# A change to a kernel

A Trainium2 kernel in raw Bass for eight cores. Each change is traced through the code before it is run; then its result is given, and at the end why.

## The inputs

From the reference program:

~~~python
kernel_name = 'mk_sandwich_d1_jaxref_1024_83c07e'
def setup_inputs(seed: int = 0):
    np.random.seed(seed)
    _w = jnp.asarray
    def _L0_attn_setup():
        import jax, jax.numpy as jnp
        import numpy as np
        D_MODEL = 1024
        NUM_HEADS = 16
        WINDOW = 128
        DISP = WINDOW // 2
        SHIFTED = True
        NEG = -9000000000000000.0
        def _create_mask(w):
            m = np.ones((w, w), dtype=np.float32)
            m[:DISP, -DISP:] = 0.0
            m[-DISP:, :DISP] = 0.0
            return jnp.asarray(m)
        key = jax.random.key(seed)
        ks = jax.random.split(key, 5)
        b, s, d = (4, 8192, D_MODEL)
        sc = 1.0 / np.sqrt(d)
        return {'x': jax.random.normal(ks[0], (b, s, d), jnp.float32), 'w_qkv': jax.random.normal(ks[1], (d, 3 * d), jnp.float32) * sc, 'b_qkv': jax.random.normal(ks[2], (3 * d,), jnp.float32) * 0.02, 'w_o': jax.random.normal(ks[3], (d, d), jnp.float32) * sc, 'b_o': jax.random.normal(ks[4], (d,), jnp.float32) * 0.02}
    _L0_attn_in = _L0_attn_setup()
    def _L0_ffn_setup():
        import jax, jax.numpy as jnp
        import numpy as np
        B, S, D = (2, 2048, 1024)
        I = 512
        E = 16
        TOP_K = 2
        def _mlp(x, wg, wu, wd):
            return jnp.einsum('bsi,id->bsd', jax.nn.silu(x @ wg) * (x @ wu), wd)
        key = jax.random.key(seed)
        ks = jax.random.split(key, 10)
        sc_d = 1.0 / np.sqrt(D)
        sc_i = 1.0 / np.sqrt(I)
        return {'x': jax.random.normal(ks[0], (B, S, D), dtype=jnp.float32), 'gate_w': jax.random.normal(ks[1], (D, E), dtype=jnp.float32) * sc_d, 'gate_b': jnp.zeros((E,), dtype=jnp.float32), 'shared_wg': jax.random.normal(ks[2], (D, I), dtype=jnp.float32) * sc_d, 'shared_wu': jax.random.normal(ks[3], (D, I), dtype=jnp.float32) * sc_d, 'shared_wd': jax.random.normal(ks[4], (I, D), dtype=jnp.float32) * sc_i, 'experts_wg': jax.random.normal(ks[5], (E, D, I), dtype=jnp.float32) * sc_d, 'experts_wu': jax.random.normal(ks[6], (E, D, I), dtype=jnp.float32) * sc_d, 'experts_wd': jax.random.normal(ks[7], (E, I, D), dtype=jnp.float32) * sc_i}
    _L0_ffn_in = _L0_ffn_setup()
    _d = {
        "L0_attn_x": _L0_attn_in["x"],
        "L0_attn_w_qkv": _L0_attn_in["w_qkv"],
        "L0_attn_b_qkv": _L0_attn_in["b_qkv"],
        "L0_attn_w_o": _L0_attn_in["w_o"],
        "L0_attn_b_o": _L0_attn_in["b_o"],
        "L0_ffn_gate_w": _L0_ffn_in["gate_w"],
        "L0_ffn_gate_b": _L0_ffn_in["gate_b"],
        "L0_ffn_shared_wg": _L0_ffn_in["shared_wg"],
        "L0_ffn_shared_wu": _L0_ffn_in["shared_wu"],
        "L0_ffn_shared_wd": _L0_ffn_in["shared_wd"],
        "L0_ffn_experts_wg": _L0_ffn_in["experts_wg"],
        "L0_ffn_experts_wu": _L0_ffn_in["experts_wu"],
        "L0_ffn_experts_wd": _L0_ffn_in["experts_wd"],
    }
    _x0 = _d["L0_attn_x"]
    _d["L0_attn_x"] = jax.random.normal(jax.random.fold_in(jax.random.key(seed), 1), (8, 4096, 1024), dtype=_x0.dtype)
    del _x0
    return _d
~~~

## The kernel

This version passes the check below. Parts that the changes do not touch are left out, as marked.

~~~python
from contextlib import ExitStack
import numpy as np
import concourse.bass as bass
import concourse.mybir as mybir
F32 = mybir.dt.float32
HALF = mybir.dt.float16
I32 = mybir.dt.int32
U8 = mybir.dt.uint8
NPHALF = np.float16
AF = mybir.ActivationFunctionType
ALU = mybir.AluOpType
AX = mybir.AxisListType
D = 1024
NE = 16
DI = 512
NQ = 2
ST = 128 * NQ
NSEG = 2 * NQ
NSLOT = 4
NCH = 24
NX = 7
GB = 4
C_REV, C_THR, C_LOW, C_J, C_P = 0, 16, 48, 304, 384
NCF = 385
NJ = 80
NOH = 6
SH_SLOT = (NE + 1) % NSLOT
NYB = 5
def build(ntok):
    nc = bass.Bass("TRN2", target_bir_lowering=False)
    NT = ntok // 128
    NG = NT // NQ
    NTILE = 2 * NT + NE - 1
    NSTEP = NTILE - NSLOT + 1
    NSH = NT
    xh = nc.dram_tensor("x", [ntok, D], F32, kind="ExternalInput")
    wqkv = nc.dram_tensor("wqkv", [D, 3 * D], F32, kind="ExternalInput")
    wo = nc.dram_tensor("wo", [D, D], F32, kind="ExternalInput")
    gatew = nc.dram_tensor("gatew", [D, NE], F32, kind="ExternalInput")
    swg = nc.dram_tensor("swg", [D, DI], F32, kind="ExternalInput")
    swu = nc.dram_tensor("swu", [D, DI], F32, kind="ExternalInput")
    swd = nc.dram_tensor("swd", [DI, D], F32, kind="ExternalInput")
    ewg = nc.dram_tensor("ewg", [NE, D, DI], F32, kind="ExternalInput")
    ewu = nc.dram_tensor("ewu", [NE, D, DI], F32, kind="ExternalInput")
    ewd = nc.dram_tensor("ewd", [NE, DI, D], F32, kind="ExternalInput")
    bqk = nc.dram_tensor("bqk", [128, 16], F32, kind="ExternalInput")
    bvcol = nc.dram_tensor("bvcol", [128, 8], F32, kind="ExternalInput")
    borow = nc.dram_tensor("borow", [1, D], F32, kind="ExternalInput")
    gbrow = nc.dram_tensor("gbrow", [1, NE], F32, kind="ExternalInput")
    consth = nc.dram_tensor("consth", [128, 512], HALF, kind="ExternalInput")
    constf = nc.dram_tensor("constf", [128, NCF], F32, kind="ExternalInput")
    outh = nc.dram_tensor("out", [ntok, D], F32, kind="ExternalOutput")
    x2h = nc.dram_tensor("x2h", [ntok, D], F32)
    z2h = nc.dram_tensor("z2h", [ntok, D], HALF)
    yh = nc.dram_tensor("yh", [NTILE * 128, D], F32)
    scr = nc.dram_tensor("scr", [NE + 1, 128, NCH * 512], HALF)
# ... lines 57 to 61 left out
    def sb(name, shape, dt, stack=ctx):
        return stack.enter_context(nc.sbuf_tensor(name, shape, dt))
    def sem(name):
        return ctx.enter_context(nc.semaphore(name))
# ... lines 66 to 104 left out
    wqkv_sb = sb("wqkv_sb", [128, 8, 3 * D], HALF, ctx_a)
    wo_sb = sb("wo_sb", [128, 8, D], HALF, ctx_a)
    xr = sb("xr", [128, NX, D], F32, ctx_a)
    z1_tm = sb("z1_tm", [128, 2, D], HALF, ctx_a)
    z1_fm = sb("z1_fm", [128, 8, ST], HALF, ctx_a)
    qf = sb("qf", [128, 8, ST], HALF, ctx_a)
    kf = sb("kf", [128, 8, ST], HALF, ctx_a)
    vt = sb("vt", [128, NQ, D], HALF, ctx_a)
    of = sb("of", [128, 8, ST], HALF, ctx_a)
    ctx_f = ExitStack()
    bobf = sb("bobf", [128, D], F32, ctx_f)
# ... lines 116 to 118 left out
    psb = sb("psb", [128, 2, 512], HALF, ctx_a)
    pts = sb("pts", [128, 2, 512], HALF, ctx_a)
    bvm = sb("bvm", [128, 8, 128], HALF, ctx_a)
    bobs = sb("bobs", [128, D], HALF, ctx_a)
    esel = sb("esel", [128, 128], HALF, ctx_a)
    gatew_sb = sb("gatew_sb", [128, 8, NE], HALF, ctx_a)
    bqk_sb = sb("bqk_sb", [128, 16], F32, ctx_a)
# ... lines 126 to 168 left out
    psa = ctx.enter_context(nc.psum_tensor("PSA", [128, 8, 512], F32))
    PS = psa.ap()
    PSH = psa.ap().bitcast(HALF)
    s_cst = sem("s_cst")
    s_bias = sem("s_bias")
    s_wqkv = sem("s_wqkv")
    s_wo_ld = sem("s_wo_ld")
    s_gw = sem("s_gw")
    s_conv0 = sem("s_conv0")
    s_conv1 = sem("s_conv1")
    s_x = [sem(f"s_xld{i}") for i in range(NX)]
    s_x2st = [sem(f"s_x2st{i}") for i in range(4)]
    s_z2st = [sem("s_z2st0"), sem("s_z2st1")]
    s_w0 = [sem(f"s_w0_{i}") for i in range(NSLOT)]
    s_wl = [sem(f"s_wl{i}") for i in range(NSLOT)]
    s_zg = [sem(f"s_zg{i}") for i in range(4)]
    s_cvs = sem("s_cvs")
    s_shw = sem("s_shw")
    s_yst = [sem(f"s_yst{i}") for i in range(3)]
    s_y1 = [sem(f"s_y1_{i}") for i in range(NYB)]
    s_y2 = [sem(f"s_y2_{i}") for i in range(NYB)]
    s_x2l = [sem(f"s_x2l{i}") for i in range(3)]
    s_ost = [sem("s_ost0"), sem("s_ost1")]
    s_tr1 = sem("s_tr1")
    s_qk = sem("s_qk")
    s_v = sem("s_v")
    s_s = sem("s_s")
    s_pt = sem("s_pt")
    s_pv = sem("s_pv")
    s_wo = sem("s_wo")
    s_tr2 = sem("s_tr2")
    s_gate = sem("s_gate")
    s_bmm = sem("s_bmm")
    s_rank = sem("s_rank")
    s_ix = sem("s_ix")
    s_zt = sem("s_zt")
    s_up = sem("s_up")
    s_ht = sem("s_ht")
    s_dn0 = sem("s_dn0")
    s_dn = sem("s_dn")
    s_su = sem("s_su")
    s_sd = sem("s_sd")
    s_qkev = sem("s_qkev")
    s_exp = sem("s_exp")
    s_of = sem("s_of")
    s_ge = sem("s_ge")
    s_z1 = sem("s_z1")
    s_z1fm = sem("s_z1fm")
    s_vev = sem("s_vev")
    s_t2 = sem("s_t2")
    s_gl = sem("s_gl")
    s_z2 = sem("s_z2")
    s_yfm = sem("s_yfm")
    s_gs = sem("s_gs")
    s_ya = sem("s_ya")
# ... lines 224 to 227 left out
    s_bvm = sem("s_bvm")
    s_bob = sem("s_bob")
    s_sub = sem("s_sub")
    s_p = sem("s_p")
    s_ptev = sem("s_ptev")
    s_x2 = sem("s_x2")
    s_glb = sem("s_glb")
    s_cnt = sem("s_cnt")
# ... lines 236 to 250 left out
    def kpf(s):
        return s.rearrange("(k p) f -> p k f", p=128)
    def flat(t):
        return t.rearrange("p a b -> p (a b)")
    def rows(dram, t, n):
        return dram[128 * t:128 * (t + n), :].rearrange("(q p) d -> p q d", p=128)
    def n_of(j, ring):
        return j // ring + 1
    def prog_gpsimd(gp):
        gp.memset(epsc[:, :], 1e-5).then_inc(s_eps, 1)
        for h in range(4):
            gp.dma_start(out=wqkv_sb[:, 2 * h:2 * h + 2, :],
                         in_=wq_r[:, 2 * h:2 * h + 2, :]).then_inc(s_wqkv, 16)
        gp.dma_start(out=wo_sb[:, :, :], in_=kpf(wo)).then_inc(s_wo_ld, 16)
        gp.dma_start(out=gatew_sb[:, :, :], in_=kpf(gatew)).then_inc(s_gw, 16)
        gp.memset(bobs[:, :], 0.0)
        gp.memset(esel[:, :], 0.0)
        gp.drain()
        gp.memset(esel[0:1, :], 1.0)
        gp.memset(esel[32:33, :], 1.0).then_inc(s_sel, 1)
        gp.dma_start(out=scr[NE][:, 0:4096].rearrange("p (k f) -> p k f", f=512),
                     in_=kpf(swg)).then_inc(s_cvs, 16)
# ... lines 273 to 276 left out
        for e in range(NE):
            s_conv = s_conv0 if e < NSLOT - 1 else s_conv1
            if e >= 1:
                gp.wait_ge(s_x2, NQ * e)
            gp.dma_start(out=scr[e][:, 0:4096].rearrange("p (k f) -> p k f", f=512),
                         in_=kpf(ewg[e])).then_inc(s_conv, 16)
# ... lines 283 to 306 left out
    def prog_sync(sp):
        def load_x(t):
            sp.dma_start(out=xr[:, t % NX, :], in_=xh[128 * t:128 * (t + 1), :]
                         ).then_inc(s_x[t % NX], 16)
# ... lines 311 to 323 left out
        for t in range(NT):
            if t == NT - NQ:
                sp.wait_ge(s_cvs, 48)
                sp.wait_ge(s_v, 4 * NG)
                sp.dma_start(out=wslot[:, 0, :].bitcast(HALF), in_=scr[NE]).then_inc(s_shw, 16)
                sp.wait_ge(s_conv0, 16 * 3 * (NSLOT - 1))
                sp.dma_start(out=wslot[:, 1, :].bitcast(HALF), in_=scr[0]).then_inc(s_w0[0], 16)
            sp.wait_ge(s_x2, t + 1)
            sp.dma_start(out=x2h[128 * t:128 * (t + 1), :], in_=xr[:, t % NX, :]
                         ).then_inc(s_x2st[t % 4], 16)
# ... lines 334 to 336 left out
            if t + NX < NT:
                sp.wait_ge(s_x2st[t % 4], 16 * n_of(t, 4))
                load_x(t + NX)
        sp.wait_ge(s_wo, NT)
        for r in range(4):
            sp.wait_ge(s_x2st[r], 16 * (NT // 4))
# ... lines 343 to 370 left out
        def load_x2(t):
            sp.dma_start(out=x2b[:, t % 3, :], in_=x2h[128 * t:128 * (t + 1), :]
                         ).then_inc(s_x2l[t % 3], 16)
# ... lines 374 to 383 left out
    def prog_tensor(pe):
        def mm8(out, lhs, rhs):
            last = None
            for kc in range(8):
                last = pe.matmul(out, lhs(kc), rhs(kc), start=(kc == 0), stop=(kc == 7))
            return last
        def z1_tr(g, q):
            t = NQ * g + q
            pe.wait_ge(s_z1, t + 1)
            if g == 0 and q == 0:
                pe.wait_ge(s_cst, 32)
            if q == 0 and g >= 2:
                pe.wait_ge(s_yfm, NQ * (g - 2))
                pe.wait_ge(s_ptev, 4 * (g - 1))
            elif q == 0 and g == 1:
                pe.wait_ge(s_z1fm, 2)
            else:
                pe.wait_ge(s_z1fm, t)
            for c in range(8):
                last = pe.transpose(PSH[:, 4, 128 * c:128 * c + 128],
                                    z1_tm[:, t % 2, 128 * c:128 * c + 128], ids)
            last.then_inc(s_tr1, 1)
        def qk(g, c):
            if c == 0:
                pe.wait_ge(s_z1fm, NQ * (g + 1))
            if c >= 2:
                pe.wait_ge(s_qkev, 16 * g + 2 * c - 2)
            elif g >= 1:
                pe.wait_ge(s_vev, 4 * (g - 1) + 3 + c)
            for which in range(2):
                off = 1024 * which + 128 * c
                last = mm8(PS[:, c % 2, ST * which:ST * which + ST],
                           lambda kc: wqkv_sb[:, kc, off:off + 128], lambda kc: z1_fm[:, kc, :])
            last.then_inc(s_qk, 1)
        def v_half(g, vi):
            q, half = vi // 2, vi % 2
            if vi < 2:
                pe.wait_ge(s_qkev, 16 * g + 14 + 2 * vi)
            else:
                pe.wait_ge(s_vev, 4 * g + vi - 1)
            mm8(PS[:, vi % 2, :], lambda kc: z1_fm[:, kc, 128 * q:128 * q + 128],
                lambda kc: wqkv_sb[:, kc, 2048 + 512 * half:2048 + 512 * half + 512]
                ).then_inc(s_v, 1)
        def scores(g, p):
            pe.wait_ge(s_qkev, 16 * g + 4 * p + 4)
            if 4 * g + p >= 2:
                pe.wait_ge(s_sub, 4 * g + p - 1)
            b = 2 + p % 2
            for ci in range(2):
                c = 2 * p + ci
                for s in range(NSEG):
                    o = ST * ci + 64 * s
                    pe.matmul(PS[0:64, b, o:o + 64],
                              qf[0:64, c, 64 * s:64 * s + 64], kf[0:64, c, 64 * s:64 * s + 64],
                              start=True, stop=True, tile_position=(0, 0))
                    last = pe.matmul(PS[64:128, b, o:o + 64],
                                     qf[64:128, c, 64 * s:64 * s + 64],
                                     kf[64:128, c, 64 * s:64 * s + 64],
                                     start=True, stop=True, tile_position=(64, 64))
            last.then_inc(s_s, 1)
        def p_tr(g, p):
            pe.wait_ge(s_p, 4 * g + p + 1)
            if p == 0:
                if g + 1 < NG:
                    pe.wait_ge(s_z1fm, NQ * (g + 2))
                else:
                    pe.wait_ge(s_yfm, NQ * (g - 1))
                    pe.wait_ge(s_ptev, 4 * g)
            elif p < 3 or g == 0:
                pe.wait_ge(s_ptev, 4 * g + p)
            else:
                pe.wait_ge(s_yfm, NQ * (g - 1) + 1)
            for blk in range(4):
                last = pe.transpose(PSH[:, 4, 128 * blk:128 * blk + 128],
                                    psb[:, p % 2, 128 * blk:128 * blk + 128], ids)
            last.then_inc(s_pt, 1)
        def pv(g, p):
            pe.wait_ge(s_ptev, 4 * g + p + 1)
            if p == 0:
                pe.wait_ge(s_vev, 4 * (g + 1))
            if 4 * g + p >= 1:
                pe.wait_ge(s_of, 4 * g + p)
            for parity in range(2):
                pe.drain()
                for ci in range(2):
                    c = 2 * p + ci
                    for s in range(parity, NSEG, 2):
                        tq = s // 2
                        for hp in range(2):
                            last = pe.matmul(
                                PS[64 * hp:64 * hp + 64, 5, ST * ci + 64 * s:ST * ci + 64 * s + 64],
                                vt[64 * parity:64 * parity + 64, tq,
                                   128 * c + 64 * hp:128 * c + 64 * hp + 64],
                                pts[64 * parity:64 * parity + 64, p % 2,
                                    ST * ci + 128 * tq + 64 * hp:ST * ci + 128 * tq + 64 * hp + 64],
                                start=True, stop=True, tile_position=(64 * parity, 64 * hp))
            last.then_inc(s_pv, 1)
            pe.drain()
        def out_proj(t):
            g, q = t // NQ, t % NQ
            pe.wait_ge(s_of, 4 * (g + 1))
            if t == 0:
                pe.wait_ge(s_bob, 1)
            else:
                pe.wait_ge(s_x2, t)
            if q == 0 and g >= 1:
                pe.wait_ge(s_gl, g)
            for jh in range(2):
                pe.matmul(PS[:, 6 + jh, :], esel[:, :], bobs[:, 512 * jh:512 * jh + 512],
                          start=True, stop=False)
                for c in range(8):
                    last = pe.matmul(PS[:, 6 + jh, :], of[:, c, 128 * q:128 * q + 128],
                                     wo_sb[:, c, 512 * jh:512 * jh + 512], start=False,
                                     stop=(c == 7))
            last.then_inc(s_wo, 1)
        def z2_tr(t):
            pe.wait_ge(s_z2, t + 1)
            g, q = t // NQ, t % NQ
            if g + 1 < NG:
                pe.wait_ge(s_ptev, 4 * (g + 1) + 3 + q)
            elif q == 0:
                pe.wait_ge(s_ptev, 4 * NG)
                pe.wait_ge(s_yfm, t)
            else:
                pe.wait_ge(s_yfm, t)
            for c in range(8):
                last = pe.transpose(PSH[:, 4, 128 * c:128 * c + 128],
                                    z2_tm[:, t % 2, 128 * c:128 * c + 128], ids)
            last.then_inc(s_tr2, 1)
        def gate(g):
            pe.wait_ge(s_yfm, NQ * (g + 1))
            pe.wait_ge(s_x2, NQ * (g + 1))
            if g == 0:
                pe.wait_ge(s_gw, 16)
            for q in range(NQ):
                t = NQ * g + q
                last = mm8(PS[:, 6, NE * q:NE * q + NE],
                           lambda kc: z2_fm[:, kc, 128 * t:128 * t + 128],
                           lambda kc: gatew_sb[:, kc, :])
            last.then_inc(s_gate, 1)
        z1_tr(0, 0)
        z1_tr(0, 1)
        pe.wait_ge(s_wqkv, 64)
        for c in range(8):
            qk(0, c)
        for vi in range(4):
            v_half(0, vi)
        for i in range(NG + 1):
            now, nxt, prv = i < NG, i + 1 < NG, i >= 1
            if now:
                scores(i, 0)
            if nxt:
                z1_tr(i + 1, 0)
            if prv:
                out_proj(NQ * (i - 1))
            if nxt:
                z1_tr(i + 1, 1)
            if now:
                scores(i, 1)
            if nxt:
                qk(i + 1, 0)
                qk(i + 1, 1)
            if now:
                p_tr(i, 0)
                scores(i, 2)
            if prv:
                out_proj(NQ * (i - 1) + 1)
            if now:
                pv(i, 0)
            if nxt:
                qk(i + 1, 2)
                qk(i + 1, 3)
            if now:
                p_tr(i, 1)
                scores(i, 3)
                pv(i, 1)
            if nxt:
                qk(i + 1, 4)
            if now:
                p_tr(i, 2)
            if nxt:
                qk(i + 1, 5)
            if now:
                pv(i, 2)
            if prv:
                z2_tr(NQ * (i - 1))
            if nxt:
                qk(i + 1, 6)
            if now:
                p_tr(i, 3)
            if nxt:
                qk(i + 1, 7)
            if now:
                pv(i, 3)
            if nxt:
                v_half(i + 1, 0)
            if prv:
                z2_tr(NQ * (i - 1) + 1)
            if nxt:
                v_half(i + 1, 1)
                v_half(i + 1, 2)
            if prv:
                gate(i - 1)
            if nxt:
                v_half(i + 1, 3)
            if i == 0:
                pe.wait_ge(s_bvm, 1)
                pe.wait_ge(s_wo_ld, 16)
                for jh in range(2):
                    last = mm8(PS[:, 6 + jh, :], lambda c: bvm[:, c, :],
                               lambda c: wo_sb[:, c, 512 * jh:512 * jh + 512])
                last.then_inc(s_bmm, 1)
        def shared_up(gi):
            sg, i = gi // 4, gi % 4
            if gi >= 2:
                pe.wait_ge(s_sh, gi - 1)
            for which in range(2):
                base = 8192 * which + 256 * i
                last = mm8(PS[:, 2 + 2 * (gi % 2) + which, :],
                           lambda k: wslot[:, 0, base + 1024 * k:base + 1024 * k + 256].bitcast(HALF),
                           lambda k: z2_fm[:, k, 512 * sg:512 * sg + 512])
            last.then_inc(s_su, 1)
        pe.wait_ge(s_shw, 16)
        pe.wait_ge(s_yfm, NT)
        pe.wait_ge(s_sub, 4 * NG)
        pe.wait_ge(s_of, 4 * NG)
        shared_up(0)
        pe.wait_ge(s_cnt, NG // GB)
        pe.wait_ge(s_vev, 4 * NG)
        pe.matmul(PS[:, 0, :], ustr, flat(cnt[:, :, :]), start=True, stop=False)
        pe.matmul(PS[:, 0, :], ones, flat(cum[:, 0:NT, :]), start=False, stop=True)
        pe.matmul(PS[:, 1, 0:NE], ones, cum[:, NT, :], start=True, stop=True).then_inc(s_rank, 1)
        shared_up(1)
        for gi in range(2, NSH):
# ... lines 618 to 625 left out
        def z_tr(j):
            pe.wait_ge(s_zg[j % 4], 16 * n_of(j, 4))
            if j >= 1:
                pe.wait_ge(s_zfm, j)
            else:
                pe.wait_ge(s_sh, NSH)
            for c in range(8):
                last = pe.transpose(PSH[:, 0, 128 * c:128 * c + 128],
                                    zt[:, j % 4, 128 * c:128 * c + 128], ids)
            last.then_inc(s_zt, 1)
        def weights_of(j):
            pe.reg_load(r_slot, t_slot[0:1, j:j + 1])
            return pe.snap(r_slot, min_val=0, max_val=NSLOT - 1)
        def chunk(v_slot, i):
            ch = wslot[:, bass.ds(v_slot, 1), 1024 * i:1024 * (i + 1)]
            return ch.rearrange("p a f -> p (a f)").bitcast(HALF)
        def address_of(mm):
            return bass.RegisterHandle(mm.ins.ins[0].regref, pe.engine)
        def up(j, v_slot):
            pe.wait_ge(s_zfm, j + 1)
            if j < NSLOT:
                for s in range(j + 1):
                    pe.wait_ge(s_w0[s], 16)
            else:
                pe.wait_ge(s_wl[(j - NSLOT) % NSLOT], 16 * n_of(j - NSLOT, NSLOT))
            if j >= 2:
# ... lines 652 to 662 left out
        def h_tr(j):
            pe.wait_ge(s_h, j + 1)
            if j >= 1:
                pe.wait_ge(s_hfm, j)
            for i in range(4):
                last = pe.transpose(PSH[:, 1, 128 * i:128 * i + 128],
                                    hb[:, j % 2, 128 * i:128 * i + 128], ids)
            last.then_inc(s_ht, 1)
        def down(j, v_slot):
            pe.wait_ge(s_hfm, j + 1)
            if j >= 1:
                pe.wait_ge(s_yd, j)
                pe.wait_ge(s_ya, j)
            else:
                pe.wait_ge(s_idx, 1)
            for half in range(2):
                for i in range(4):
# ... lines 680 to 682 left out
                    pe.free_register(address_of(mm))
                mm.then_inc(s_dn0 if half == 0 else s_dn, 1)
        def forget(v_slot, first):
            n = int(first.name.split("_")[-1])
            pe.free_register(bass.RegisterHandle(f"PE_tmp_{n - 2}", pe.engine))
            pe.free_register(v_slot.val)
# ... lines 689 to 718 left out
    def prog_scalar(act):
        def norm(stage, t, rs, nm, src, dst):
            k = 2 * stage + t % 2
            act.wait_ge(s_var[stage], t + 1)
            act.activation(out=rs, in_=mva[:, k, 1:2], func=AF.Ln, bias=epsc[:, 0:1], scale=1.0)
            act.drain()
            act.activation(out=rs, in_=rs, func=AF.Exp, scale=-0.5)
            act.drain()
            act.activation(out=nm, in_=ngm[:, k:k + 1], func=AF.Identity, bias=0.0, scale=rs)
            act.drain()
            return act.activation(out=dst, in_=src, func=AF.Identity, bias=nm, scale=rs)
        def ln1(t):
            if t >= 2:
                act.wait_ge(s_tr1, t - 1)
            norm(0, t, rsa[:, t % 2:t % 2 + 1], nma[:, t % 2:t % 2 + 1],
                 xr[:, t % NX, :], z1_tm[:, t % 2, :]).then_inc(s_z1, 1)
        def ln2(t):
            ps = PS[:, 6:8, :].rearrange("p a b -> p (a b)")
            norm(1, t, rsa[:, 2 + t % 2:3 + t % 2], nma[:, 2 + t % 2:3 + t % 2], ps, ps
                 ).then_inc(s_t2, 1)
        def ln3(t):
            if t >= 2:
                act.wait_ge(s_z2st[t % 2], 16 * (t // 2))
                act.wait_ge(s_tr2, t - 1)
            norm(2, t, rstd3[:, t:t + 1], nmr3[:, t:t + 1], xr[:, t % NX, :], z2_tm[:, t % 2, :]
                 ).then_inc(s_z2, 1)
        def copy(out, src):
            return act.activation(out=out, in_=src, func=AF.Identity, bias=0.0, scale=1.0)
        def z1_evac(t):
            act.wait_ge(s_tr1, t + 1)
            if t % 2 == 0 and t >= 2:
                act.wait_ge(s_v, 2 * t)
            copy(z1_fm[:, :, 128 * (t % 2):128 * (t % 2) + 128],
                 PSH[:, 4, :].rearrange("p (a c) -> p a c", c=128)).then_inc(s_z1fm, 1)
        def z2_evac(t):
            act.wait_ge(s_tr2, t + 1)
            copy(z2_fm[:, :, 128 * t:128 * t + 128],
                 PSH[:, 4, :].rearrange("p (a c) -> p a c", c=128)).then_inc(s_yfm, 1)
        def qk_evac(g, c):
            act.wait_ge(s_qk, 8 * g + c + 1)
            if g >= 1:
                act.wait_ge(s_s, 4 * (g - 1) + c // 2 + 1)
            act.activation(out=qf[:, c, :], in_=PS[:, c % 2, 0:ST], func=AF.Identity,
                           bias=bqk8[:, c:c + 1], scale=0.125).then_inc(s_qkev, 1)
            act.activation(out=kf[:, c, :], in_=PS[:, c % 2, ST:2 * ST], func=AF.Identity,
                           bias=bqk_sb[:, 8 + c:9 + c], scale=1.0).then_inc(s_qkev, 1)
        def v_evac(g, vi):
            act.wait_ge(s_v, 4 * g + vi + 1)
            if g >= 1:
                act.wait_ge(s_pv, 4 * g)
            copy(vt[:, vi // 2, 512 * (vi % 2):512 * (vi % 2) + 512], PS[:, vi % 2, :]
                 ).then_inc(s_vev, 1)
        def exps(g, p):
            act.wait_ge(s_sub, 4 * g + p + 1)
            if 4 * g + p >= 2:
                act.wait_ge(s_pt, 4 * g + p - 1)
            act.activation(out=psb[:, p % 2, :], in_=sm[:, p % 2, :],
                           func=AF.Exp).then_inc(s_exp, 1)
        def o_evac(g, p):
            act.wait_ge(s_pv, 4 * g + p + 1)
            if g >= 1:
                act.wait_ge(s_wo, NQ * g)
            copy(of[:, 2 * p:2 * p + 2, :], PS[:, 5, :].rearrange("p (a c) -> p a c", c=ST)
                 ).then_inc(s_of, 1)
        def logits(g):
            n = g // GB
            q0 = NQ * (g % GB)
            act.wait_ge(s_gate, g + 1)
            if n >= 2:
                act.wait_ge(s_glb, n - 1)
            copy(glr[:, n % 2, q0:q0 + NQ, :],
                 PS[:, 6, 0:NQ * NE].rearrange("p (q e) -> p q e", e=NE)).then_inc(s_gl, 1)
        def gate_exp(n):
            act.wait_ge(s_glb, n + 1)
            act.activation(out=ge[:, :, :], in_=gl[:, :, :], func=AF.Exp,
                           scale=-1.0).then_inc(s_ge, 1)
        act.wait_ge(s_eps, 1)
        ln1(0)
        ln1(1)
        z1_evac(0)
        z1_evac(1)
        ln1(2)
        ln1(3)
        act.wait_ge(s_bq8, 1)
        for c in range(8):
            qk_evac(0, c)
        for vi in range(4):
            v_evac(0, vi)
        for i in range(NG + 1):
            now, nxt, prv = i < NG, i + 1 < NG, i >= 1
            a = NQ * (i - 1)
            if nxt:
                z1_evac(NQ * (i + 1))
            if now:
                exps(i, 0)
            if nxt:
                z1_evac(NQ * (i + 1) + 1)
            if prv:
                ln2(a)
            if now:
                exps(i, 1)
            if nxt:
                qk_evac(i + 1, 0)
                qk_evac(i + 1, 1)
            if now:
                exps(i, 2)
            if prv:
                ln3(a)
            if now:
                o_evac(i, 0)
            if prv:
                ln2(a + 1)
            if nxt:
                qk_evac(i + 1, 2)
                qk_evac(i + 1, 3)
            if now:
                o_evac(i, 1)
                exps(i, 3)
            if nxt:
                qk_evac(i + 1, 4)
            if prv:
                ln3(a + 1)
            if nxt:
                qk_evac(i + 1, 5)
            if now:
                o_evac(i, 2)
            if prv:
                z2_evac(a)
            if nxt:
                qk_evac(i + 1, 6)
                qk_evac(i + 1, 7)
            if now:
                o_evac(i, 3)
            if nxt:
                v_evac(i + 1, 0)
            if prv:
                z2_evac(a + 1)
            if nxt:
                v_evac(i + 1, 1)
            if i + 2 < NG:
                ln1(NQ * (i + 2))
            if nxt:
                v_evac(i + 1, 2)
            if prv:
                logits(i - 1)
            if nxt:
                v_evac(i + 1, 3)
            if i + 2 < NG:
                ln1(NQ * (i + 2) + 1)
            if i > GB and i % GB == 1:
                gate_exp(i // GB - 1)
        gate_exp(NG // GB - 1)
        for gi in range(NSH):
            act.wait_ge(s_su, gi + 1)
            if gi == 20:
                for r in range(2):
                    act.wait_ge(s_z2st[r], 16 * (NT // 2))
            act.activation(out=hss[:, gi // 4, gi % 4, :], in_=PS[:, 2 + 2 * (gi % 2), :],
                           func=AF.Silu).then_inc(s_sgs, 1)
        def silu(j):
            act.wait_ge(s_up, j + 1)
            if j >= 2:
                act.wait_ge(s_h, j - 1)
            act.activation(out=gs[:, j % 2, :], in_=PS[:, 2 + 2 * (j % 2), :],
                           func=AF.Silu).then_inc(s_gs, 1)
        silu(0)
        for j in range(NTILE):
            if j + 1 < NTILE:
                silu(j + 1)
            act.wait_ge(s_dn, j + 1)
            if j >= 3:
                act.wait_ge(s_yst[j % 3], 16 * n_of(j - 3, 3))
            act.activation(out=ysb[:, j % 3, 512:1024], in_=PS[:, 7, :], func=AF.Identity,
                           bias=0.0, scale=1.0).then_inc(s_ya, 1)
            act.wait_ge(s_yd, j + 1)
# ... lines 894 to 896 left out
        def norm3(t):
            act.wait_ge(s_x2l[t % 3], 16 * n_of(t, 3))
            if t >= 2:
                act.wait_ge(s_o, t - 1)
            act.activation(out=acc[:, t % 2, :], in_=x2b[:, t % 3, :], func=AF.Identity,
                           bias=nmr3[:, t:t + 1], scale=rstd3[:, t:t + 1]).then_inc(s_z2f, 1)
# ... lines 903 to 921 left out
    def prog_vector(v):
        def stats(dst, src):
            v.drain()
            v.bn_stats(bnst[:, 0, :], src[:, 0:512])
            v.bn_stats(bnst[:, 1, :], src[:, 512:1024])
            v.drain()
            return v.bn_aggr(dst, flat(bnst.ap()))
        def norm_stats(stage, t, src):
            k = 2 * stage + t % 2
            stats(mva[:, k, :], src)
            v.drain()
            v.tensor_scalar(out=ngm[:, k:k + 1], in0=mva[:, k, 0:1], scalar1=-1.0, scalar2=None,
                            op0=ALU.mult, op1=ALU.bypass).then_inc(s_var[stage], 1)
        def stats1(t):
            if t >= 2:
                v.wait_ge(s_z1, t - 1)
            v.wait_ge(s_x[t % NX], 16 * n_of(t, NX))
            norm_stats(0, t, xr[:, t % NX, :])
        def stats2(t):
            v.wait_ge(s_wo, t + 1)
            norm_stats(1, t, PS[:, 6:8, :].rearrange("p a b -> p (a b)"))
        def x2_add(t):
            v.wait_ge(s_t2, t + 1)
            x = xr[:, t % NX, :]
            v.tensor_tensor(out=x, in0=PS[:, 6:8, :].rearrange("p a b -> p (a b)"), in1=x,
                            op=ALU.add).then_inc(s_x2, 1)
        def stats3(t):
            if t >= 2:
                v.wait_ge(s_z2, t - 1)
            norm_stats(2, t, xr[:, t % NX, :])
        def sub_max(g, p):
            sc = PS[:, 2 + p % 2, :].rearrange("p (s t) -> p s t", t=64)
            v.wait_ge(s_s, 4 * g + p + 1)
            v.tensor_reduce(mx[:, p % 2, :], sc, axis=AX.X, op=ALU.max)
            v.drain()
            if 4 * g + p >= 2:
                v.wait_ge(s_exp, 4 * g + p - 1)
            v.tensor_tensor(out=sm[:, p % 2, :].rearrange("p (s t) -> p s t", t=64), in0=sc,
                            in1=mx[:, p % 2, :].unsqueeze(2).broadcast_to([128, 8, 64]),
                            op=ALU.subtract).then_inc(s_sub, 1)
        def normalise(g, p):
            pr = psb[:, p % 2, :].rearrange("p (s t) -> p s t", t=64)
            v.wait_ge(s_exp, 4 * g + p + 1)
            v.drain()
            v.tensor_reduce(ssum[:, :], pr, axis=AX.X, op=ALU.add)
            v.drain()
            v.reciprocal(rr[:, :], ssum[:, :])
            v.drain()
            v.tensor_tensor(out=pr, in0=pr, in1=rr[:, :].unsqueeze(2).broadcast_to([128, 8, 64]),
                            op=ALU.mult).then_inc(s_p, 1)
        def pt_evac(g, p):
            v.wait_ge(s_pt, 4 * g + p + 1)
            if 4 * g + p >= 2:
                v.wait_ge(s_pv, 4 * g + p - 1)
            v.tensor_copy(pts[:, p % 2, :], PSH[:, 4, 0:512]).then_inc(s_ptev, 1)
        nt = GB * NQ
        def over_q(col):
            return col.unsqueeze(2).broadcast_to([128, nt, NE])
# ... lines 980 to 992 left out
        def gating_bias(n):
            v.wait_ge(s_gl, GB * (n + 1))
            v.drain()
            v.tensor_tensor(out=gl[:, :, :], in0=glr[:, n % 2, :, :],
                            in1=gbb[:, :].unsqueeze(1).broadcast_to([128, nt, NE]),
                            op=ALU.add).then_inc(s_glb, 1)
        def gating_first(n):
            o1 = oh1[:, nt * n:nt * (n + 1), :]
            v.wait_ge(s_ge, n + 1)
            v.tensor_scalar(out=ge[:, :, :], in0=ge[:, :, :], scalar1=1.0, scalar2=None,
                            op0=ALU.add, op1=ALU.bypass)
            v.drain()
            v.reciprocal(gl[:, :, :], ge[:, :, :])
            v.drain()
            first_best(o1, m1)
            v.scalar_tensor_tensor(out=gl[:, :, :], in0=o1, scalar=-2.0, in1=gl[:, :, :],
                                   op0=ALU.mult, op1=ALU.add)
            v.drain()
# ... lines 1011 to 1023 left out
        def gating_count(n):
            for t in range(nt * n, nt * (n + 1)):
                last = v.tensor_tensor(out=cum[:, t + 1, :], in0=cum[:, t, :], in1=cnt[:, t, :],
                                       op=ALU.add)
                if t + 1 < nt * (n + 1):
                    v.drain()
            last.then_inc(s_cnt, 1)
        stats1(0)
        stats1(1)
        v.wait_ge(s_cst, 32)
        v.tensor_scalar(out=bqk8[:, :], in0=bqk_sb[:, 0:8], scalar1=0.125, scalar2=None,
                        op0=ALU.mult, op1=ALU.bypass).then_inc(s_bq8, 1)
        v.memset(cum[:, 0, :], 0.0)
        stats1(2)
        stats1(3)
        v.wait_ge(s_bias, 80)
        v.tensor_copy(bvm[:, :, :], bvc[:, :].unsqueeze(2).broadcast_to([128, 8, 128])
                      ).then_inc(s_bvm, 1)
        for i in range(NG + 1):
            now, prv = i < NG, i >= 1
            a = NQ * (i - 1)
            if now:
                sub_max(i, 0)
                normalise(i, 0)
            if prv:
                stats2(a)
            if now:
                sub_max(i, 1)
            if prv:
                x2_add(a)
            if now:
                pt_evac(i, 0)
                normalise(i, 1)
                sub_max(i, 2)
            if prv:
                stats3(a)
            if now:
                normalise(i, 2)
            if prv:
                stats2(a + 1)
            if now:
                pt_evac(i, 1)
            if prv:
                x2_add(a + 1)
            if now:
                sub_max(i, 3)
            if prv:
                stats3(a + 1)
            if now:
                pt_evac(i, 2)
                normalise(i, 3)
            if i + 2 < NG:
                stats1(NQ * (i + 2))
            if now:
                pt_evac(i, 3)
            if i + 2 < NG:
                stats1(NQ * (i + 2) + 1)
            if i == 0:
                v.wait_ge(s_bmm, 1)
                for r in (0, 32):
                    v.tensor_tensor(out=bobf[r:r + 1, :], in0=bobf[r:r + 1, :],
                                    in1=PS[r:r + 1, 6:8, :].rearrange("p a b -> p (a b)"),
                                    op=ALU.add)
                v.drain()
                v.wait_ge(s_sel, 1)
                v.tensor_copy(bobs[0:1, :], bobf[0:1, :])
                v.tensor_copy(bobs[32:33, :], bobf[32:33, :])
                v.drain()
                v.tensor_tensor(out=bobs[32:33, :], in0=bobf[32:33, :], in1=bobs[32:33, :],
                                op=ALU.subtract).then_inc(s_bob, 1)
            n = (i - 1) // GB - 1
            if n >= 0:
                if i % GB == 1:
                    gating_bias(n)
                elif i % GB == 2:
                    gating_first(n)
                elif i % GB == 3:
                    gating_second(n)
                else:
                    gating_count(n)
        n = NG // GB - 1
        gating_bias(n)
        gating_first(n)
# ... lines 1107 to 1183 left out
        def shared_gate_up(gi):
            h = hss[:, gi // 4, gi % 4, :]
            v.wait_ge(s_sgs, gi + 1)
            v.tensor_tensor(out=h, in0=h, in1=PS[:, 3 + 2 * (gi % 2), :],
                            op=ALU.mult).then_inc(s_sh, 1)
        for gi in range(NSH):
            if 3 * gi < 2 * NT:
                for i in range(3 * gi, min(3 * gi + 3, 2 * NT)):
                    one_hot(i)
            elif 3 * gi < 2 * NT + 3:
                v.wait_ge(s_ix, 2 * NT)
                v.tensor_scalar(out=ixf[:, :], in0=PS[:, 6, NJ:2 * NJ], scalar1=128.0,
# ... lines 1196 to 1200 left out
        def z_evac(j):
            v.wait_ge(s_zt, j + 1)
            if j >= 2:
                v.wait_ge(s_up, j - 1)
            v.tensor_copy(zfm[:, j % 2, :], PSH[:, 0, 0:D]).then_inc(s_zfm, 1)
        def gate_up(j):
            v.wait_ge(s_gs, j + 1)
            if j >= 2:
                v.wait_ge(s_ht, j - 1)
            v.tensor_tensor(out=hb[:, j % 2, :], in0=gs[:, j % 2, :],
                            in1=PS[:, 3 + 2 * (j % 2), :], op=ALU.mult).then_inc(s_h, 1)
        def h_evac(j):
            v.wait_ge(s_ht, j + 1)
            if j >= 2:
                v.wait_ge(s_dn, j - 1)
            v.tensor_copy(hfm[:, j % 2, :], PSH[:, 1, 0:DI]).then_inc(s_hfm, 1)
        def y_evac(j):
            v.wait_ge(s_dn0, j + 1)
            if j >= 3:
                v.wait_ge(s_yst[j % 3], 16 * n_of(j - 3, 3))
            v.tensor_copy(ysb[:, j % 3, 0:512], PS[:, 6, :]).then_inc(s_yd, 1)
# ... lines 1222 to 1251 left out
        def finish(t):
            v.wait_ge(s_o, t + 1)
            v.scalar_tensor_tensor(out=ob[:, t % 2, :], in0=ob[:, t % 2, :],
                                   scalar=mr4[:, t % 2:t % 2 + 1], in1=x2b[:, t % 3, :],
                                   op0=ALU.subtract, op1=ALU.add).then_inc(s_fin, 1)
# ... lines 1257 to 1270 left out
def _permute_wqkv(w_qkv):
    w = np.asarray(w_qkv, np.float32)
    idx = np.zeros(3 * D, np.int64)
    for c in range(8):
        for j in range(128):
            h = 2 * c + (1 if j >= 64 else 0)
            m = j % 64
            idx[128 * c + j] = h * 192 + m
# ... lines 1279 to 1283 left out
def _host_layout(b_qkv, b_o, gate_b):
    bqk = np.zeros((128, 16), np.float32)
    b_qkv = np.asarray(b_qkv, np.float32)
    for c in range(8):
        for p in range(128):
            h = 2 * c + (1 if p >= 64 else 0)
            m = p % 64
            bqk[p, c] = b_qkv[h * 192 + m]
# ... lines 1292 to 1335 left out
~~~

## The check

Each version is built for the chip and then run in the instruction-level simulator with its race detector on. The run must end, and the outputs must be finite and agree with the reference within bounds. A version can fail by a data race, a semaphore race, a deadlock, NaN or inf, wrong values, a read of memory that it has not written, or a refusal by the build. The simulator fills memory that was never written with NaN and refuses most reads of bytes that still belong to an earlier tile. The race detector takes semaphore waits and drains, with what follows from them, as order. Queue order serves between TensorE's matmuls and transposes, except in the row-tile case below; on another engine it does not order a compute instruction's write after an earlier compute instruction's read, whatever the distance. It also counts as data races, when nothing orders them, two engines on one PSUM bank and 32-partition quadrant, reads included; two matmuls from different row tiles of one tiling mode into one bank and quadrant; and two Pool instructions in which different Q7 cores both read or both write the same 16 partitions, the cores being counted from each operand's start partition. A wait on an engine's compute instruction covers its earlier compute instructions. Most reads of SBUF or PSUM bytes last written under another tensor's name are refused, padding included.

## Change 1, to the kernel above

~~~diff
--- before.py
+++ after.py
@@ -457,45 +457,47 @@
                 last = pe.transpose(PSH[:, 4, 128 * blk:128 * blk + 128],
                                     psb[:, p % 2, 128 * blk:128 * blk + 128], ids)
             last.then_inc(s_pt, 1)
-        def pv(g, p):
-            pe.wait_ge(s_ptev, 4 * g + p + 1)
-            if p == 0:
-                pe.wait_ge(s_vev, 4 * (g + 1))
-            if 4 * g + p >= 1:
-                pe.wait_ge(s_of, 4 * g + p)
-            for parity in range(2):
+        def pv(g, p, parity):
+            if parity == 0:
+                pe.wait_ge(s_ptev, 4 * g + p + 1)
+                if p == 0:
+                    pe.wait_ge(s_vev, 4 * (g + 1))
+                if 4 * g + p >= 1:
+                    pe.wait_ge(s_of, 4 * g + p)
+            elif g + 1 == NG:
                 pe.drain()
-                for ci in range(2):
-                    c = 2 * p + ci
-                    for s in range(parity, NSEG, 2):
-                        tq = s // 2
-                        for hp in range(2):
-                            last = pe.matmul(
-                                PS[64 * hp:64 * hp + 64, 5, ST * ci + 64 * s:ST * ci + 64 * s + 64],
-                                vt[64 * parity:64 * parity + 64, tq,
-                                   128 * c + 64 * hp:128 * c + 64 * hp + 64],
-                                pts[64 * parity:64 * parity + 64, p % 2,
-                                    ST * ci + 128 * tq + 64 * hp:ST * ci + 128 * tq + 64 * hp + 64],
-                                start=True, stop=True, tile_position=(64 * parity, 64 * hp))
-            last.then_inc(s_pv, 1)
-            pe.drain()
-        def out_proj(t):
+            for ci in range(2):
+                c = 2 * p + ci
+                for s in range(parity, NSEG, 2):
+                    tq = s // 2
+                    for hp in range(2):
+                        last = pe.matmul(
+                            PS[64 * hp:64 * hp + 64, 5, ST * ci + 64 * s:ST * ci + 64 * s + 64],
+                            vt[64 * parity:64 * parity + 64, tq,
+                               128 * c + 64 * hp:128 * c + 64 * hp + 64],
+                            pts[64 * parity:64 * parity + 64, p % 2,
+                                ST * ci + 128 * tq + 64 * hp:ST * ci + 128 * tq + 64 * hp + 64],
+                            start=True, stop=True, tile_position=(64 * parity, 64 * hp))
+            if parity == 1:
+                last.then_inc(s_pv, 1)
+        def out_proj(t, jh):
             g, q = t // NQ, t % NQ
-            pe.wait_ge(s_of, 4 * (g + 1))
-            if t == 0:
-                pe.wait_ge(s_bob, 1)
-            else:
-                pe.wait_ge(s_x2, t)
-            if q == 0 and g >= 1:
-                pe.wait_ge(s_gl, g)
-            for jh in range(2):
-                pe.matmul(PS[:, 6 + jh, :], esel[:, :], bobs[:, 512 * jh:512 * jh + 512],
-                          start=True, stop=False)
-                for c in range(8):
-                    last = pe.matmul(PS[:, 6 + jh, :], of[:, c, 128 * q:128 * q + 128],
-                                     wo_sb[:, c, 512 * jh:512 * jh + 512], start=False,
-                                     stop=(c == 7))
-            last.then_inc(s_wo, 1)
+            if jh == 0:
+                pe.wait_ge(s_of, 4 * (g + 1))
+                if t == 0:
+                    pe.wait_ge(s_bob, 1)
+                else:
+                    pe.wait_ge(s_x2, t)
+                if q == 0 and g >= 1:
+                    pe.wait_ge(s_gl, g)
+            pe.matmul(PS[:, 6 + jh, :], esel[:, :], bobs[:, 512 * jh:512 * jh + 512],
+                      start=True, stop=False)
+            for c in range(8):
+                last = pe.matmul(PS[:, 6 + jh, :], of[:, c, 128 * q:128 * q + 128],
+                                 wo_sb[:, c, 512 * jh:512 * jh + 512], start=False,
+                                 stop=(c == 7))
+            if jh == 1:
+                last.then_inc(s_wo, 1)
         def z2_tr(t):
             pe.wait_ge(s_z2, t + 1)
             g, q = t // NQ, t % NQ
@@ -530,33 +532,43 @@
             v_half(0, vi)
         for i in range(NG + 1):
             now, nxt, prv = i < NG, i + 1 < NG, i >= 1
+            a = NQ * (i - 1)
             if now:
                 scores(i, 0)
             if nxt:
                 z1_tr(i + 1, 0)
             if prv:
-                out_proj(NQ * (i - 1))
+                out_proj(a, 0)
             if nxt:
                 z1_tr(i + 1, 1)
+            if prv:
+                out_proj(a, 1)
             if now:
                 scores(i, 1)
+                p_tr(i, 0)
             if nxt:
                 qk(i + 1, 0)
                 qk(i + 1, 1)
             if now:
-                p_tr(i, 0)
                 scores(i, 2)
-            if prv:
-                out_proj(NQ * (i - 1) + 1)
-            if now:
-                pv(i, 0)
+                pv(i, 0, 0)
             if nxt:
                 qk(i + 1, 2)
+            if now:
+                pv(i, 0, 1)
+            if prv:
+                out_proj(a + 1, 0)
+            if now:
+                p_tr(i, 1)
+            if prv:
+                out_proj(a + 1, 1)
+            if now:
+                scores(i, 3)
+                pv(i, 1, 0)
+            if nxt:
                 qk(i + 1, 3)
             if now:
-                p_tr(i, 1)
-                scores(i, 3)
-                pv(i, 1)
+                pv(i, 1, 1)
             if nxt:
                 qk(i + 1, 4)
             if now:
@@ -564,28 +576,31 @@
             if nxt:
                 qk(i + 1, 5)
             if now:
-                pv(i, 2)
-            if prv:
-                z2_tr(NQ * (i - 1))
+                pv(i, 2, 0)
+            if prv:
+                z2_tr(a)
             if nxt:
                 qk(i + 1, 6)
             if now:
+                pv(i, 2, 1)
                 p_tr(i, 3)
             if nxt:
                 qk(i + 1, 7)
             if now:
-                pv(i, 3)
+                pv(i, 3, 0)
             if nxt:
                 v_half(i + 1, 0)
-            if prv:
-                z2_tr(NQ * (i - 1) + 1)
+            if now:
+                pv(i, 3, 1)
             if nxt:
                 v_half(i + 1, 1)
+            if prv:
+                z2_tr(a + 1)
+            if nxt:
                 v_half(i + 1, 2)
+                v_half(i + 1, 3)
             if prv:
                 gate(i - 1)
-            if nxt:
-                v_half(i + 1, 3)
             if i == 0:
                 pe.wait_ge(s_bvm, 1)
                 pe.wait_ge(s_wo_ld, 16)
@@ -808,63 +823,64 @@
             now, nxt, prv = i < NG, i + 1 < NG, i >= 1
             a = NQ * (i - 1)
             if nxt:
-                z1_evac(NQ * (i + 1))
+                z1_evac(a + 4)
             if now:
                 exps(i, 0)
             if nxt:
-                z1_evac(NQ * (i + 1) + 1)
+                z1_evac(a + 5)
             if prv:
                 ln2(a)
+            if nxt:
+                qk_evac(i + 1, 0)
             if now:
                 exps(i, 1)
             if nxt:
-                qk_evac(i + 1, 0)
                 qk_evac(i + 1, 1)
-            if now:
+                qk_evac(i + 1, 2)
+            if now:
+                o_evac(i, 0)
                 exps(i, 2)
             if prv:
                 ln3(a)
-            if now:
-                o_evac(i, 0)
+            if nxt:
+                qk_evac(i + 1, 3)
+            if now:
+                o_evac(i, 1)
             if prv:
                 ln2(a + 1)
             if nxt:
-                qk_evac(i + 1, 2)
-                qk_evac(i + 1, 3)
-            if now:
-                o_evac(i, 1)
+                qk_evac(i + 1, 4)
+            if now:
                 exps(i, 3)
             if nxt:
-                qk_evac(i + 1, 4)
+                qk_evac(i + 1, 5)
+            if prv:
+                z2_evac(a)
+            if nxt:
+                qk_evac(i + 1, 6)
+            if now:
+                o_evac(i, 2)
             if prv:
                 ln3(a + 1)
             if nxt:
-                qk_evac(i + 1, 5)
-            if now:
-                o_evac(i, 2)
-            if prv:
-                z2_evac(a)
-            if nxt:
-                qk_evac(i + 1, 6)
                 qk_evac(i + 1, 7)
+                v_evac(i + 1, 0)
             if now:
                 o_evac(i, 3)
-            if nxt:
-                v_evac(i + 1, 0)
+            if i + 2 < NG:
+                ln1(a + 6)
+            if nxt:
+                v_evac(i + 1, 1)
             if prv:
                 z2_evac(a + 1)
             if nxt:
-                v_evac(i + 1, 1)
+                v_evac(i + 1, 2)
             if i + 2 < NG:
-                ln1(NQ * (i + 2))
-            if nxt:
-                v_evac(i + 1, 2)
+                ln1(a + 7)
+            if nxt:
+                v_evac(i + 1, 3)
             if prv:
                 logits(i - 1)
-            if nxt:
-                v_evac(i + 1, 3)
-            if i + 2 < NG:
-                ln1(NQ * (i + 2) + 1)
             if i > GB and i % GB == 1:
                 gate_exp(i // GB - 1)
         gate_exp(NG // GB - 1)
@@ -1048,13 +1064,14 @@
             if prv:
                 stats2(a)
             if now:
+                pt_evac(i, 0)
                 sub_max(i, 1)
             if prv:
                 x2_add(a)
             if now:
-                pt_evac(i, 0)
                 normalise(i, 1)
                 sub_max(i, 2)
+                pt_evac(i, 1)
             if prv:
                 stats3(a)
             if now:
@@ -1062,22 +1079,19 @@
             if prv:
                 stats2(a + 1)
             if now:
-                pt_evac(i, 1)
+                pt_evac(i, 2)
+                sub_max(i, 3)
             if prv:
                 x2_add(a + 1)
             if now:
-                sub_max(i, 3)
+                normalise(i, 3)
             if prv:
                 stats3(a + 1)
-            if now:
-                pt_evac(i, 2)
-                normalise(i, 3)
-            if i + 2 < NG:
-                stats1(NQ * (i + 2))
             if now:
                 pt_evac(i, 3)
             if i + 2 < NG:
-                stats1(NQ * (i + 2) + 1)
+                stats1(a + 6)
+                stats1(a + 7)
             if i == 0:
                 v.wait_ge(s_bmm, 1)
                 for r in (0, 32):
~~~

### Trace

1. Hunks in order.
- `pv(g, p, parity)`: one parity per call. Waits stay at parity 0. The leading and trailing drains go, and the middle drain stays only for `g + 1 == NG`. Touches bank 5, `vt`, `pts`, `s_pv`.
- `out_proj(t, jh)`: one half per call, waits at `jh == 0`, `s_wo` at `jh == 1`. Banks 6 and 7.
- PE loop: `p_tr(i, 0)` earlier, pv halves spread, `gate` after `v_half(i+1, 3)`.
- ScalarE loop: `qk_evac`, `o_evac`, `exps`, `ln1`, `z2_evac`, `logits` reordered. `a + 4` = NQ*(i+1), `a + 6` = NQ*(i+2).
- VectorE loop: `pt_evac` calls earlier, `sub_max(i, 3)` after `pt_evac(i, 2)`, both `stats1` at the end.

2. Index rewrite. i=0 gives a=-2, so `a+4`=2, `a+5`=3, `a+6`=4, `a+7`=5; the old forms give 2, 3, 4, 5. Uses of bare `a` stand under `prv`, so no negative tile is reached.

3. Row tiles in bank 5. Parity 0 uses rows 0-63 and parity 1 rows 64-127, both writing all four quadrants of bank 5. Can they meet without a drain?
For i < NG-1 the instructions between are: p=0 `qk(i+1, 2)`; p=1 `qk(i+1, 3)`; p=2 `z2_tr(a)` (when prv) and `qk(i+1, 6)`; p=3 `v_half(i+1, 0)`. Each holds 128-row matmuls, which use both row halves.
Such a matmul is not a row tile of the 64-row mode, so queue order serves from parity 0 to it and from it to parity 1. The Trainium skill, TensorE page, also states that matmuls complete in program order, though its PSUM page warns about differing row tiles. At i = NG-1 nothing stands between for p = 0, 1 and 3, and `elif g + 1 == NG: pe.drain()` stands there. The order rests on that full-array matmul.

4. Parity 1 of p-1 to parity 0 of p: `pe.wait_ge(s_of, 4 * g + p)` needs `o_evac` of p-1, which waited for `s_pv`. At g=1, p=0 it is s_of >= 4. At g=0, p=0 there is no earlier pv. Removing the outer drains leaves this pair ordered.
In `scores`, tile (0,0) writes partitions 0-63 and (64,64) writes 64-127, so quadrants differ; banks 2/3 are not bank 5. The `s_pv` increment on the last parity 1 matmul covers the earlier ones, the parity 0 ones through the full-array matmul or the drain.

5. Bank 4. PE order at middle i: z1_tr 0, z1_tr 1, p_tr 0, 1, 2, z2_tr(a), p_tr 3, z2_tr(a+1). Take i=5, a=8.
- z1_tr(6,0): s_yfm 8 and s_ptev 20, covering the evacuations of z2_tr(7) and p_tr(4,3).
- z1_tr(6,1): s_z1fm 13. p_tr(5,0): s_z1fm 14.
- p_tr 1, 2: s_ptev 21, 22. z2_tr(8): s_ptev 23.
- p_tr(5,3): s_yfm 9. z2_tr(9): s_ptev 24.
Every writer waits for the preceding reader. At i=0, p_tr(0,3) uses s_ptev 3. At i=NG, z2_tr(a) waits s_ptev 4*NG and z2_tr(a+1) waits s_yfm.

6. Can ScalarE and PE block each other? i=5, g=6.
- `o_evac(5,0)` waits s_wo 10, that is `out_proj(9, 1)`. PE reaches it after scores(2), pv(0,0), qk(6,2), pv(0,1), `out_proj(9,0)` (s_x2 9, from ln2(8)), and p_tr(5,1) (s_p 22, from exps(5,1)). ln2(8) and exps(5,1) both precede o_evac(5,0). qk(6,2) needs s_qkev 98, from qk_evac 0, also earlier.
- qk_evac 2 needs qk(6,2) and scores(1), both issued. qk_evac 3 follows pv(1,0), which needs s_of 21 from o_evac 0, earlier.
- qk(6,4) needs 102, from qk_evac 2. qk(6,5) needs 104, from qk_evac 3, after p_tr 2 with exps 2. qk(6,6) needs 106, from qk_evac 4.
- z2_evac(8) needs z2_tr(8), behind pv(2,0) with s_of 22 from o_evac 1; ln3(8) is earlier.
- o_evac 2 follows qk_evac 6, whose scores(3) is issued.
- qk_evac 7 needs qk(6,7): s_qkev 108 from qk_evac 5, after p_tr 3 with s_yfm 9 from z2_evac(8).
- v_evac 0 waits s_pv 24, pv(3,1), which follows v_half 0 and has no wait; pv(3,0) needs s_of 23 from o_evac 2, earlier.
- v_half 1 needs 112, from qk_evac 7. z2_tr(9) needs ln3(9), earlier. v_half 2 and 3 need s_vev 25 and 26, from v_evac 0 and 1. The gate needs s_yfm 10, before logits.
No wait points forward in a cycle.

7. VectorE in the same trip.
- pt_evac 0 needs p_tr 0: s_p 21 from normalise 0 and s_z1fm 14, produced without sub_max 1. scores(1) before it needs s_sub 20.
- pt_evac 1 needs p_tr 1, behind `out_proj(9,0)`; x2_add(8) and normalise 1 stand before.
- normalise 2 needs exps 2, behind o_evac 0, whose needs are met by then. stats2(9) needs s_wo 10.
- pt_evac 2 needs p_tr 2: s_p 23 from normalise 2, qk_evac 2 for qk(6,4), and pt_evac 1 for pv(1,0). None needs sub_max 3.
- sub_max 3 precedes exps 3, and stats2(9) precedes ln2(9), as ScalarE requires.
- pt_evac 3 needs p_tr 3 with normalise 3 and z2_evac(8), fed by stats3(8), earlier.

8. First and last trips. At i=0 z1_tr(1,0) needs s_z1 3, given by ln1(2). ln1(4) needs stats1(4), placed before `v.wait_ge(s_bmm, 1)`, so the bias matmul behind v_half(1,3) is reachable.
At i=NG-1 nxt parts vanish: o_evac 0 waits for out_proj(a+1,1), whose x2_add(a) and p_tr 1 needs precede it. At i=NG only LN, out_proj, z2 and gate remain, with stats, ln2, x2_add, stats3, ln3 in dependency order.

9. Overwrites.
- `of`: s_wo wait. `vt`: s_pv 4*g. `pts`: s_pv 4*g+p-1. `qf`/`kf`: s_s wait. `z1_fm`: s_v 2t.
- `mx` half reuse: sub_max 2 after sub_max 0 has drains of both normalises; sub_max 3 after sub_max 1 has normalise 1 and 2; sub_max(i+1,1) after sub_max(i,3) has normalise 3.
- `ssum`, `rr`, `bnst` begin behind drains.
- `mva`/`ngm` for stats1 wait s_z1 t-1. stats1(a+7) directly after stats1(a+6) uses the other column. `rsa`/`nma` columns see drains of intervening norms.

10. Banks 6 and 7. Both halves of out_proj follow the s_x2 wait, so the earlier reader is done. `stats2` waits s_wo, set after half 1. gate waits s_x2 2*(g+1); next out_proj with q=0 waits s_gl. gate's later place breaks neither wait.

11. x loads and z2 stores: partly left out in prog_sync. Printed `load_x` needs s_x2 and s_x2st. Load a+7 needs x2_add(a), ahead of stats1(a+7).

12. Weighing. No cycle and no unguarded overwrite emerged. The riskiest access is parity 1 writing bank 5 after parity 0 without a drain, closed by the intervening full-array `qk` or `v_half` and, in the last group, by `elif g + 1 == NG: pe.drain()`. Should that order not count, a data race would come first. The forecast is a pass.

Verdict before the run: it passes the check (chance of passing: 77 in 100).

### Result

The version failed with a data race.

~~~text
PsumBankConflict: PSUM bank conflict (core 0): PE WRITE(PSA) and the earlier PE WRITE(PSA) both use PSUM bank 5, partitions 0-31, and nothing orders them: the earlier instruction is PE instruction #283 and engine PE is only synchronized with PE instructions through #244. PSUM collision: two Tensor Engine matmuls from different row tiles (stationary operands at SBUF partitions 0 and 64, tiling mode 64x64) write the same PSUM bank quadrant (partitions 0-63 and 0-63) without ordering. The PE array runs different row tiles of one tiling mode concurrently; on trn2 this is NRT error 1004 (PSUM_COLLISION) at 4 or more fp32 columns per matmul and silently wrong sums at 1-2 columns.
Prior Instruction I-3194 :  PE Matmult out=[dt.float32@PSA_set+2944:[[4096, 64], [1, 64]]] in=[dt.float16@pts_set+384:[[1024, 64], [1, 64]], dt.float16@vt_set+1152:[[2048, 64], [1, 64]]] start_tensor_calc=True stop_tensor_calc=True tile_size=(64, 64) tile_position=(0, 0) 
Current Instruction I-3213 :  PE Matmult out=[dt.float32@PSA_set+2624:[[4096, 64], [1, 64]]] in=[dt.float16@pts_set+65536:[[1024, 64], [1, 64]], dt.float16@vt_set+131072:[[2048, 64], [1, 64]]] start_tensor_calc=True stop_tensor_calc=True tile_size=(64, 64) tile_position=(64, 0) 
~~~

## Trying a fix

The message names two matmuls of `pv`, p=0. The earlier, offset 2944 = 5*512+384, is parity 0 at tile (0, 0) with ci=1, s=2. The current one, offset 2624 = 5*512+64, is parity 1 at tile (64, 0) with ci=0, s=1. Both write bank 5, partitions 0-63. The earlier is PE #283; PE is synchronized only through #244. The columns differ, but the bank and quadrant do not. The change confined the middle drain to `elif g + 1 == NG:`; elsewhere it leaves `qk`, `z2_tr` or `v_half` between the parities, and queue order through a full-array instruction is no completion wait across row tiles. Every p needs PE's earlier work finished before parity 1. An unconditional drain there supplies it and keeps the spread order. Parity 0 already waits for `s_of`, so the outer drains may stay out.

~~~diff
--- before.py
+++ after.py
@@ -465,5 +465,5 @@
                 if 4 * g + p >= 1:
                     pe.wait_ge(s_of, 4 * g + p)
-            elif g + 1 == NG:
+            else:
                 pe.drain()
             for ci in range(2):
~~~

Each parity 1 call now starts with a drain, so all parity 0 matmuls of its p are complete before bank 5 is written from the other row tile. That is four drains a group, with no new semaphore wait, so no new cycle. `s_of` orders parity 1 before the next parity 0. The remaining risk is a fault in the reordered ScalarE and VectorE loops that this race hid; a recount of banks 4, 6 and 7 found none. Chance of passing: 91 in 100.

The patched version passed the check.

The run confirms that a drain before every parity 1 cures the reported race and that the reordered loops pass with it; the patched version was not run on a chip. The drain orders more than needed: it also waits for the `qk`, `z2_tr` or `v_half` between the parities, while only the parity 0 matmuls have to be complete. "Parity 0 already waits for `s_of`" fails for `g = 0`, `p = 0`, where no earlier `pv` exists.

## Why change 1 failed

The check's rule decides: queue order serves TensorE except across row tiles of one tiling mode in one bank and quadrant. In the passing kernel a `pe.drain()` opened every parity. The Trainium skill, on its PSUM page, makes software responsible for synchronizing row tiles on one bank. Its TensorE page says that matmuls complete in order, and sixteen 256-column matmuls stand between here, so a chip collision looks unlikely; that was not run.

The trace in hindsight. Step 3 went wrong: "queue order serves from parity 0 to it and from it to parity 1." It chained two queue-order edges through a full-array matmul, which the check does not take as order between the two row tiles. The printed code showed no wait on parity 0's completion: parity 0 increments nothing, and `qk(i + 1, 2)` waits only on `s_qkev`. The surviving drain under `g + 1 == NG` marked the reliance on intervening work in all other groups.

Step 4 repeats the error in its reason "through the full-array matmul"; its conclusion that a wait on `s_pv` covers parity 0 holds, because the check lets a wait on an engine's compute instruction cover its earlier compute instructions. Step 12 named the right access and the right failure, then closed it with the same assumption. The wait values recounted in steps 5 to 8 hold, and the patched version keeps that reordering.

To carry over. When a drain between matmuls of different row tiles of one tiling mode into one PSUM bank and quadrant is removed, look for a semaphore wait or drain on the earlier tile's completion; full-array matmuls placed between them do not count as order in this check.
